# A change to a kernel

A Trainium2 kernel in raw Bass. Each change is traced through the code before it is run; then its result is given, and at the end why.

## The inputs

The reference program's inputs, by name, type and shape:

~~~text
L0_attn_x: float32 [4, 512, 128]
L0_attn_W_dq: float32 [64, 128]
L0_attn_W_uq: float32 [128, 64]
L0_attn_W_dkv: float32 [64, 128]
L0_attn_W_uk: float32 [128, 64]
L0_attn_W_uv: float32 [128, 64]
L0_attn_W_o: float32 [128, 128]
L0_ffn_router_w: float32 [128, 8]
L0_ffn_w0_kernel: float32 [8, 128, 688]
L0_ffn_w1_kernel: float32 [8, 128, 688]
L0_ffn_wo_kernel: float32 [8, 688, 128]
L1_attn_Wq: float32 [128, 128]
L1_attn_Wk: float32 [128, 128]
L1_attn_Wv: float32 [128, 128]
L1_attn_Wo: float32 [128, 128]
L1_attn_bo: float32 [128]
L1_ffn_Wr1: float32 [128, 32]
L1_ffn_br1: float32 [32]
L1_ffn_Wr2: float32 [32, 8]
L1_ffn_br2: float32 [8]
L1_ffn_Ws1: float32 [128, 512]
L1_ffn_bs1: float32 [512]
L1_ffn_Ws2: float32 [512, 128]
L1_ffn_bs2: float32 [128]
L1_ffn_We1: float32 [8, 128, 512]
L1_ffn_be1: float32 [8, 512]
L1_ffn_We2: float32 [8, 512, 128]
L1_ffn_be2: float32 [8, 128]
~~~

## The kernel

This version passes the check below. Parts that the changes do not touch are left out, as marked.

~~~python
from contextlib import ExitStack
import concourse.bass as bass
from concourse import mybir
F32 = mybir.dt.float32
F32R = mybir.dt.float32r
BF16 = mybir.dt.bfloat16
ALU = mybir.AluOpType
ACT = mybir.ActivationFunctionType
AX = mybir.AxisListType.X
P = 128
BATCH, SEQ, C = 4, 512, 128
TOK = BATCH * SEQ
TILES = TOK // P
# ... lines 14 to 16 left out
G, E = 8, 8
GTOK = TOK // G
CAP = (int(2.0 * GTOK / E) + 3) // 4 * 4
HID0 = 688
HCH = -(-HID0 // P)
HP = 8 * -(-HID0 // (8 * HCH))
HSZ = [min(HP, HID0 - HP * c) for c in range(HCH)]
SLOTS = E * CAP
SPLITS0 = HCH // 2
SPLIT_AT = {HCH - SPLITS0 + k: slice(2 * HP * k, min(2 * HP * (k + 1), HID0)) for k in range(SPLITS0)}
OUT0 = [2, 3, 4, 7]
DOWN0 = [4, 7]
TURN = [2, 4]
RING0 = 4
EP = SLOTS // P
HID1 = 512
ICH = HID1 // P
# ... lines 34 to 40 stand in the diff
HD = C // NH
KVL = 64
QUADS = NH // 4
UNITS = BATCH * QUADS
SCALE = float(HD) ** -0.5
NEG = -1e30
MROW = 3 * HD
MAXIMA = [(r, blocks) for r in range(4) for blocks in ((QT - 2, 0), (QT - 1,), (1,))]
NMAX = len(MAXIMA)
MAX_FIRST = [0, 2, 3, 5, 6, 8, 9, 10]
MAX_SECOND = {0: 1, 2: 4, 4: 7, 7: 11}
WEIGH = [(kt, q, q + (SEQ - P * kt) // 2) for kt in range(QT) for q in (P * kt, P * kt + (SEQ - P * kt) // 2)][:5]
WEIGH_LAST = [(QT - 2, SEQ - P, SEQ), (QT - 1, SEQ - P, SEQ)]
VW = 32
F1_LOADS = 6
EARLY = 4 * SLOTS // HID1
SPLIT_ORDER = [("up", e) for e in range(EARLY)] + [("router", 0)] + [("up", e) for e in range(EARLY, E1)] + \
# ... lines 58 to 66 left out
def constants():
# ... lines 68 to 83 left out
    part("q_lo")[:, 0] = np.where(lane // HD == 1, -1.0, 0.0)
    part("k_lo")[:, 0] = np.where(lane // HD == 2, -1.0, np.where((lane == MROW) | (lane == MROW + 1), 1.0, 0.0))
    part("k_one")[:, 0] = np.where((lane == MROW) | (lane == MROW + 1), 1.0, 0.0)
    return t
class Chain:
    def __init__(self, eng, sem):
        self.eng, self.sem, self.n, self.i, self.per = eng, sem, 0, None, 0
    def step(self, ins):
        self.need(self.mark(ins))
    def mark(self, ins):
        ins.then_inc(self.sem, 1)
        self.n += 1
        return self.n
    def need(self, n):
        self.eng.wait_ge(self.sem, n if self.i is None else self.i * self.per + n)
    def loop(self, i, per):
        self.i, self.per, self.start = i, per, self.n
# ... lines 101 to 104 left out
def program(nc, a, const, out):
    ctx = ExitStack()
    with ctx:
# ... lines 108 to 118 left out
        def const_part(name, rows=P):
            lo, hi = CONST_AT[name]
            return K[0:rows, lo:hi]
        IDENT, IOTA = const_part("ident"), const_part("iota")
# ... lines 123 to 131 left out
        X = sb("X", [P, TILES, C])
# ... lines 133 to 146 left out
        lg, ex, raw, eq, key, m1, rest, m2, place = [te("r_" + n) for n in
                                                   "lg ex raw eq key m1 rest m2 place".split()]
# ... lines 149 to 197 left out
        part, total = eo_f[:, TOK:TOK + 512], eo_f[:, TOK + 512:TOK + 1024]
        wT = eo_f[0:VW, TOK + 1024:TOK + 1024 + TOK // 2].bitcast(BF16)
        awk, at = {}, 0
        for n, rows, cols in (("dq", KVL, C), ("uq", C, KVL), ("dkv", KVL, C), ("uk", C, KVL), ("uv", C, KVL),
                              ("o", C, C), ("q1", C, C), ("k1", C, C), ("v1", C, C), ("o1", C, C),
                              ("uqT", KVL, C), ("woT0", C, C), ("mqT", C, C), ("keffT", KVL, C), ("veff", KVL, C), ("be1_rows", E1 * ICH, P), ("be2_rows", E1, C)):
            awk[n] = eo_f[0:rows, at:at + cols]
# ... lines 205 to 207 left out
        wq_rep = sb("wq_rep", [P, NH, 4, HD])
        wk_rep = sb("wk_rep", [P, NH, 4, HD])
# ... lines 210 to 222 left out
        prod = wide_part(0, 2 * NH * NH * HD).rearrange("p (s x) -> p s x", s=2)
        pvp = wide_part(4, 2 * NH * HD * NH).rearrange("p (s x) -> p s x", s=2)
# ... lines 225 to 228 left out
        vT_t = eo_f[:, 1024:1024 + 4 * C].rearrange("p (s d h) -> p s d h", s=4, d=HD)
        sc_t = eo_f[:, 1536:1536 + 4 * NH * NH].rearrange("p (s q k) -> p s q k", s=4, q=NH)
        pr_t = eo_f[:, 2560:2560 + 4 * NH * NH].rearrange("p (s q k) -> p s q k", s=4, q=NH)
        hmax, hsum, hrec = [sb(n, [P, 4, NH]) for n in ("hmax", "hsum", "hrec")]
        pvs = sb("pvs", [P, 2, NH, HD])
        heads_d = nc.dram_tensor("heads_d", (BATCH, NH, SEQ, HD), F32).ap()
        orec = sb("orec", [P, 16])
        otmp = sb("otmp", [P, 16, HD])
        prepared = [(uqT, KVL, C), (woT0, C, C), (wq_rep[:, :, 0:3, :], C, C), (mqT, C, C), (keffT, KVL, C), (veff, KVL, C),
                    (wk_rep[:, :, 0:3, :], C, C), (wv[:, :], C, C)] + \
                   [(wqkv[:, C * n:C * n + C], C, C) for n in range(3)] + \
                   [(woT1[:, :], C, C), (be1c[:, :, :].rearrange("p e c -> p (e c)"), P, E1 * ICH), (be2c[:, :], P, E1)]
        repeated = (2, 6)
        pairs = [ctx.enter_context(nc.psum_tensor(f"banks{n}", [P, 2, 512], F32)) for n in range(4)]
        B = [pairs[n // 2][:, n % 2, :] for n in range(8)]
        x_in, ident_in, const_in, aw_in, f0_in, f1_in, consts_up, zeros_up, x_out = [
            sem(n) for n in "x_in ident_in const_in aw_in f0_in f1_in consts_up zeros_up x_out".split()]
        vec_self, act_self, pool_self = sem("vec_self"), sem("act_self"), sem("pool_self")
        prep_ps, prep_sb = sem("prep_ps"), sem("prep_sb")
        ln = sems("ln", "var std xn xt_ps xt xl")
        split_h, split_l, d1_in = sem("split_h"), sem("split_l"), sem("d1_in")
        mx0 = sems("mx0", "w_in0 w_in1 wo_in0 wo_in1 wh wl oh ol m1 p1 m1c p2 gates gt cmb ei el hh rest")
        F0 = ("logits shifted ex disp disp_ps up gelu hid down eo eot_ps eot ct_ps ct out x")
# ... lines 252 to 258 stand in the diff
            s["half"] = half
            s["split"] = {3: 0, 5: 1}.get(half)
            s["pass"] = {0: 0, 2: 1}.get(half)
        def projected(n):
            return 2 + n if isinstance(n, int) and n < 6 else 6
        block = ctx.enter_context(nc.Block())
        def head_products(u, slot, q0, q1):
            n = q1 - q0
            q4 = qk_t[:, slot, 0:C].rearrange("p (q d) -> p q d", q=NH)[:, q0:q1, :].unsqueeze(2).to_broadcast([P, n, NH, HD])
            k4 = qk_t[:, slot, C:2 * C].rearrange("p (k d) -> p k d", k=NH).unsqueeze(1).to_broadcast([P, n, NH, HD])
            return prod[:, slot % 2, :].rearrange("p (q k d) -> p q k d", q=NH, k=NH)[:, q0:q1, :, :], q4, k4
        def expert_weights(n):
            which, e = SPLIT_ORDER[n]
            if which == "router":
                return wr1[:, :], wr1_h[:, :], wr1_l[:, :]
            if which == "up":
# ... lines 275 to 283 left out
        def _(sp):
            sp.dma_start(IDENT, const[:, 0:P]).then_inc(ident_in, 16)
# ... lines 286 to 330 left out
            def mixing(s):
                with sp.Fori(0, BATCH) as i:
                    for n in range(4):
                        sp.wait_ge(s["o"], 4 * i + n + 1)
                        sp.dma_start(heads_d[bass.ds(i, 1), :, P * n:P * n + P, :].rearrange("b h p d -> p (b h) d"),
                                     o_all[:, bass.ds(4 * i + n, 1), :].rearrange("p t (h d) -> p (t h) d", h=NH))\
                          .then_inc(s["o_out"], 16)
                    sp.wait_ge(s["o_out"], 64 * i + 64)
                    rows = heads_d[bass.ds(i, 1), :, :, :].rearrange("b h s d -> (b h s d)")
                    sp.dma_start(o_rows[:, bass.ds(4 * i, 4), :], rows.rearrange("(t p c) -> p t c", p=P, c=C))\
                      .then_inc(s["rows"], 16)
# ... lines 342 to 358 left out
        def _(pool):
# ... lines 360 to 365 left out
            def first_low(s):
                pool.wait_ge(mx0["wh"], SPLITS0 * (E * s["pass"] + 1))
                pool.tensor_tensor(w_l[0][:, :, :], w_f[0], w_h[:, :, :].bitcast(F32), ALU.subtract).then_inc(mx0["wl"], SPLITS0)
            def low_parts(s):
                def pair(i, last=False):
                    for n in range(2):
                        e = E * s["pass"] + 2 * i + n
                        for k, (rows, c) in enumerate(((HP, slice(0, HCH - 1)), (HSZ[-1], slice(HCH - 1, HCH)))):
                            pool.wait_ge(mx0["oh"], 2 * e + k + 1)
                            pool.tensor_tensor(wo_l[n][0:rows, c, :], wo_s[n][0:rows, c, :], wo_h[0:rows, n, c, :].bitcast(F32),
                                               ALU.subtract).then_inc(mx0["ol"], 1)
                        if not (last and n == 1):
                            gate(4 * i + 2 * n + 2, 1 - n)
                            for k, hc in enumerate(SPLIT_AT.values()):
                                pool.wait_ge(mx0["wh"], SPLITS0 * (e + 1) + k + 1)
                                pool.tensor_tensor(w_l[1 - n][:, :, hc], w_f[1 - n][:, :, hc], w_h[:, :, hc].bitcast(F32),
                                                   ALU.subtract).then_inc(mx0["wl"], 1)
                def gate(t, half):
                    rows = wide[:, bass.ds(t, 2), :].rearrange("p t (e c) -> p t e c", e=E)
                    dst = cmb[:, 2 * half:2 * half + 2, :].rearrange("p t (e c) -> p t e c", e=E)
                    pool.tensor_tensor(dst, rows, rest[:, bass.ds(t, 2), :].unsqueeze(3).to_broadcast([P, 2, E, CAP]), ALU.mult)\
# ... lines 387 to 392 left out
                pair(E // 2 - 1, last=True)
            def values(s):
                def fill(b, j):
                    pool.tensor_copy(va[j][:, :, :, 0:HD],
                                     vtok[:, bass.ds(4 * b, 4), 4 * HD * j:4 * HD * (j + 1)]
                                     .rearrange("p t (r d) -> p t r d", r=4)).then_inc(s["va"], 1)
                pool.wait_ge(s["v"], 4)
                for j in range(4):
                    ins = pool.memset(va[j][:, :, :, :], 0.0)
                ch.step(ins)
                for j in range(4):
                    pool.memset(va[j][:, :, :, HD:HD + 1], 1.0)
                for j in range(4):
                    fill(0, j)
                with pool.Fori(0, 3) as i:
                    for j in range(4):
                        pool.wait_ge(s["pv"], 4 * i + j + 1)
                        fill(i + 1, j)
            def mixing(s):
# ... lines 412 to 423 stand in the diff
                        pool.wait_ge(s["pv_free"], u - 1)
                    p4 = pr_t[:, j, :, :].unsqueeze(2).to_broadcast([P, NH, HD, NH])
                    v4 = vT_t[:, j, :, :].unsqueeze(1).to_broadcast([P, NH, HD, NH])
                    pool.tensor_tensor(pvp[:, j % 2, :].rearrange("p (q d k) -> p q d k", q=NH, d=HD), p4, v4, ALU.mult)\
                        .then_inc(s["pv"], 1)
                def step(u, j, first=False, last=False):
                    if not last:
# ... lines 431 to 437 stand in the diff
                    step(u, u)
                with pool.Fori(1, BATCH - 1) as i:
                    for n in range(4):
                        step(4 * i + n, n)
                for n in range(4):
                    step(12 + n, n, last=(n == 3))
                weigh(15, 3)
            def bias_row(s):
                pool.wait_ge(ln["xt"], BLOCKS * s["half"] + 1)
                pool.memset(h1[RH:RH + 1, :], 1.0).then_inc(s["ones_row"], 1)
            def split_weights():
                for n in range(SPLITS):
                    full, hi, lo = expert_weights(n)
                    pool.wait_ge(split_h, n + 1)
                    pool.tensor_tensor(lo, full, hi.bitcast(F32), ALU.subtract).then_inc(split_l, 1)
                pool.wait_ge(split_l, SPLITS)
            def mixture1(s):
                bias_row(s)
                for k in range(BLOCKS * ICH):
                    pool.wait_ge(s["silu"], k + 1)
                    pool.tensor_tensor(hid_l[:, k % RING, :], hid_f[:, k % RING, :],
                                       hid_h[:, k % RING, :].bitcast(F32), ALU.subtract).then_inc(s["rest_s"], 1)
                def add(i, e):
# ... lines 461 to 463 left out
                    if e == E - 1 and not (isinstance(i, int) and i == 0):
                        pool.wait_ge(s["out"], i)
                    pool.tensor_tensor(total if e == E - 1 else part, part, wout[:, e % 2, :], ALU.add).then_inc(s["sum"], 1)
                for e in range(1, E):
                    add(0, e)
                with pool.Fori(1, BLOCKS) as i:
                    for e in range(1, E):
                        add(i, e)
# ... lines 472 to 481 left out
        def _(act):
# ... lines 483 to 493 left out
            def high_weights(first, last):
                for n in range(first, last):
# ... lines 496 to 499 left out
            def take(k):
                dst, rows, cols = prepared[k]
                act.wait_ge(prep_ps, k + 1)
                src = B[k % 2][0:rows, 0:cols]
                if k in repeated:
                    src = src.rearrange("p (h d) -> p h d", h=NH).unsqueeze(2).to_broadcast([P, NH, 3, HD])
                act.activation(dst, src, ACT.Copy).then_inc(prep_sb, 1)
            def mixture0(s, first):
                norm(s)
                act.wait_ge(s["shifted"], 1)
                act.activation(ex[:, :, :], lg[:, :, :], ACT.Exp).then_inc(s["ex"], 1)
                act.activation(unused[:, :], IDENT[0:1, 0:1], ACT.Gelu_apprx_tanh)
# ... lines 512 to 530 left out
                def high(c, i, n, first, last):
                    if c < 2:
                        rows, cc = ((HP, slice(0, HCH - 1)), (HSZ[-1], slice(HCH - 1, HCH)))[c]
                        if c == 0:
                            act.wait_ge(mx0[f"wo_in{n}"], 32 * (i + 1) + 16 * E * s["pass"])
                        act.activation(wo_h[0:rows, n, cc, :], wo_s[n][0:rows, cc, :], ACT.Copy).then_inc(mx0["oh"], 1)
                    elif c == 2 and not (first and n == 0):
                        outputs(i if n else i - 1, 1 - n)
                    elif c in SPLIT_AT and not (last and n == 1):
# ... lines 540 to 543 left out
                def pair(i, first=False, last=False):
                    for n in range(2):
                        for c in range(HCH):
# ... lines 547 to 551 left out
                            high(c, i, n, first, last)
# ... lines 553 to 557 left out
                pair(E // 2 - 1, last=True)
# ... lines 559 to 568 left out
            def mixture1(s):
# ... lines 570 to 575 left out
                act.activation(ex[:, :, :], lg[:, :, :], ACT.Exp).then_inc(s["ex"], 1)
# ... lines 577 to 589 left out
                def expert(i, e):
                    for c in range(ICH):
                        hidden(BLOCKS * ICH + E * ICH * i + ICH * e + c, (ICH * e + c) % RING, e, c, c + 1 < ICH)
                        if c == 1:
                            act.wait_ge(s["wb_ps"], E * i + e + 1)
                            if not (isinstance(i, int) and i == 0 and e < 2):
# ... lines 596 to 608 left out
            def attention(s):
                norm(s)
                def hi(n, k):
                    act.wait_ge(s["a_full"], n + 1)
                    if isinstance(n, int) and 2 <= n < 6:
                        act.wait_ge(s["a_free"], n - 1)
                    act.activation(qk_hi[:, k, :], B[projected(n)], ACT.Identity, bias=(K_ONE if k else 0.0)).then_inc(s["a_hi"], 1)
                def max_hi(n, u, j):
                    act.wait_ge(s["a_full"], n + 1)
                    if not (isinstance(u, int) and u == 0):
                        act.wait_ge(s["nm_dma"], 32 * u)
                    act.activation(nm[:, 0, :], B[6][0:4, :], ACT.Identity, scale=-1.0).then_inc(s["nm_hi"], 1)
                def step(u, j, base, do):
                    n = base
                    for x in range(8):
                        kt, rp = x // 2, x % 2
                        q0 = P * kt
                        act.wait_ge(s["st"], 8 * u + x + 1)
                        act.activation(pt[:, kt, 2 * rp:2 * rp + 2, q0:SEQ], pairs[1 + rp][:, :, q0:SEQ],
                                       ACT.Exp, scale=SCALE).then_inc(s["exp"], 1)
                        if x in (0, 4) and "a" in do:
                            hi(n, x // 4)
                            n += 1
                        if x == 1 and "o" in do:
                            act.wait_ge(s["pv"], u)
                            act.activation(osb, B[7], ACT.Copy).then_inc(s["os"], 1)
                        if x == 2 and "m" in do:
                            max_hi(n, u + 1, (j + 1) % 4)
                            n += 1
# ... lines 638 to 642 left out
                    act.activation(vtok[:, 4 * q:4 * q + 4, :].rearrange("p t c -> p (t c)"), B[2 + q], ACT.Copy)\
                       .then_inc(s["v"], 1)
                step(0, 0, 7, "am")
                with act.Fori(0, 3) as i:
                    for n in range(4):
                        step(4 * i + 1 + n, (1 + n) % 4, 10 + 16 * i + 4 * n, "amo")
                step(13, 1, 58, "mo")
                norm_std(0, TILES - QT)
                step(14, 2, 60, "mo")
                step(15, 3, 62, "o")
                act.wait_ge(s["pv"], UNITS)
                act.activation(osb, B[7], ACT.Copy).then_inc(s["os"], 1)
                norm_std(TILES - QT, TILES)
            def mixing(s):
                norm(s)
                def evacuate(u, j):
# ... lines 659 to 665 stand in the diff
                       .then_inc(s["qkv"], 1)
                def exponentials(u, j):
                    act.wait_ge(s["sub"], u + 1)
                    act.activation(pr_t[:, j, :, :], sc_t[:, j, :, :], ACT.Exp, scale=SCALE).then_inc(s["ex"], 1)
                def turned(b):
                    act.wait_ge(s["ot_ps"], b + 1)
                    act.activation(o_T[:, :], B[6], ACT.Copy).then_inc(s["ot"], 1)
                for u in range(2):
                    evacuate(u, u)
                for u in range(5):
                    evacuate(u + 2, (u + 2) % 4)
                    exponentials(u, u % 4)
# ... lines 678 to 686 stand in the diff
                    exponentials(u, u % 4)
                    if u == 14:
                        norm_std(0, TILES - 8)
                turned(BATCH - 2)
                norm_std(TILES - 8, TILES - 4)
                turned(BATCH - 1)
                norm_std(TILES - 4, TILES)
            norm_std(0, TILES)
            mixture0(PH[0], True)
            attention(PH[1])
            mixture0(PH[2], False)
            mixture1(PH[3])
            mixing(PH[4])
            mixture1(PH[5])
        @block.vector
        def _(dve):
            ch = Chain(dve, vec_self)
            def bc(col, n=E):
                return col.unsqueeze(2).to_broadcast([P, TILES, n])
            def bce(row):
                return row.unsqueeze(1).to_broadcast([P, TILES, E])
            def tables():
                dve.wait_ge(ident_in, 16)
                dve.wait_ge(const_in, 32)
                dve.tensor_copy(ident_b[:, :], IDENT)
# ... lines 712 to 716 left out
            def norm_stats(t0, t1):
# ... lines 718 to 725 left out
                dve.tensor_scalar(std[:, t0:t1], mv[:, t0:t1, 1], EPS, None, ALU.add).then_inc(ln["var"], 1)
            def norm_apply(t0, t1, part):
                dve.wait_ge(ln["std"], part)
                ch.step(dve.reciprocal(rstd[:, t0:t1], std[:, t0:t1]))
                for t in range(t0, t1):
                    dve.tensor_scalar(XN[:, t, :], X[:, t, :], mv[:, t, 0:1], rstd[:, t:t + 1], ALU.subtract, ALU.mult)\
                       .then_inc(ln["xn"], 1)
            def norm(s):
                for q in range(BLOCKS):
                    dve.wait_ge(ln["xt"], BLOCKS * s["half"] + q + 1)
                    cols = slice(512 * q, 512 * q + 512)
                    dve.tensor_tensor(XTL[:, cols], B[q % 2], XTH[:, cols].bitcast(F32), ALU.subtract)\
                       .then_inc(ln["xl"], 1)
            def softmax(s, bank):
                dve.wait_ge(s["logits"], 1)
                lps = bank[:, 0:TILES * E].rearrange("p (t e) -> p t e", e=E)
                ch.step(dve.tensor_reduce(top[:, :], lps, AX, ALU.max))
                dve.tensor_tensor(lg[:, :, :], lps, bc(top[:, :]), ALU.subtract).then_inc(s["shifted"], 1)
                dve.wait_ge(s["ex"], 1)
                ch.step(dve.tensor_reduce(sm[:, :], ex[:, :, :], AX, ALU.add))
                ch.step(dve.reciprocal(rs[:, :], sm[:, :]))
                ch.step(dve.tensor_tensor(raw[:, :, :], ex[:, :, :], bc(rs[:, :]), ALU.mult))
            def first_max(src, gate, one_hot):
                ch.step(dve.tensor_reduce(gate[:, :], src[:, :, :], AX, ALU.max))
                ch.step(dve.tensor_tensor(eq[:, :, :], src[:, :, :], bc(gate[:, :]), ALU.is_equal))
                ch.step(dve.tensor_tensor(key[:, :, :], eq[:, :, :], bce(REV), ALU.mult))
                ch.step(dve.tensor_reduce(km[:, :], key[:, :, :], AX, ALU.max))
                ch.step(dve.tensor_tensor(one_hot[:, :, :], key[:, :, :], bc(km[:, :]), ALU.is_equal))
            def kept(ps, one_hot):
                ch.step(dve.scalar_tensor_tensor(one_hot[:, :, :], ps, float(CAP), one_hot[:, :, :], ALU.is_lt, ALU.mult))
            def place_of(ps, one_hot, at):
                return dve.scalar_tensor_tensor(at[:, :, :], ps, 1.0, one_hot[:, :, :], ALU.add, ALU.mult)
            def mixture0(s, first):
# ... lines 759 to 765 left out
                ch.step(dve.scalar_tensor_tensor(rest[:, :, :], m1[:, :, :], 0.5, raw[:, :, :], ALU.is_lt, ALU.mult))
# ... lines 767 to 775 left out
                ch.step(dve.tensor_tensor(m2[:, :, :], m2[:, :, :], bc(some2[:, :]), ALU.mult))
# ... lines 777 to 780 left out
                dve.tensor_tensor(place[:, :, :], place[:, :, :], key[:, :, :], ALU.add).then_inc(mx0["gates"], 1)
                dve.wait_ge(mx0["gates"], s["pass"] + 1)
                def gate_table():
                    ch.step(dve.tensor_tensor(m1[:, :, :], m1[:, :, :], bc(gate1[:, :]), ALU.mult))
                    ch.step(dve.tensor_tensor(m2[:, :, :], m2[:, :, :], bc(gate2[:, :]), ALU.mult))
                    dve.tensor_tensor(rest[:, :, :], m1[:, :, :], m2[:, :, :], ALU.add).then_inc(mx0["gt"], 1)
                def low_inputs(g):
                    dve.wait_ge(mx0["ei"], G * s["pass"] + g + 1)
                    dve.tensor_tensor(ei_l[:, :, g, :], B[5 + g % 2].rearrange("p (e c) -> p e c", e=E),
                                      ei_h[:, :, g, :].bitcast(F32), ALU.subtract).then_inc(mx0["el"], 1)
                for t in range(TILES):
                    dve.tensor_tensor(wide[:, t, :].rearrange("p (e c) -> p e c", e=E),
                                      IOTA.unsqueeze(1).to_broadcast([P, E, CAP]),
                                      place[:, t, :].unsqueeze(2).to_broadcast([P, E, CAP]), ALU.is_equal).then_inc(s["disp"], 1)
# ... lines 795 to 799 left out
                with dve.Fori(0, E // 2) as i:
                    for n in range(2):
                        for c in range(HCH):
# ... lines 803 to 806 left out
                            dve.tensor_tensor(hid0_f[0:m, ring, :], hid0_f[0:m, ring, :], B[2 + c % 2][0:m, :], ALU.mult)\
                               .then_inc(s["hid"], 1)
                            dve.wait_ge(mx0["hh"], E * HCH * s["pass"] + k + 1)
                            dve.tensor_tensor(hid0_l[0:m, ring, :], hid0_f[0:m, ring, :], hid0_h[0:m, ring, :].bitcast(F32),
                                              ALU.subtract).then_inc(mx0["rest"], 1)
# ... lines 812 to 822 left out
            def add_half(s, q, ps):
                dve.wait_ge(s["out"], q + 1)
                xq = X[:, 4 * q:4 * q + 4, :].rearrange("p t c -> p (t c)")
                ins = dve.scalar_tensor_tensor(xq, ps, 0.5, xq, ALU.mult, ALU.add)
                ins.then_inc(s["x"], 1)
                dve.wait_ge(s["x"], q + 1)
            def mixture1(s):
# ... lines 830 to 832 left out
                ch.step(dve.scalar_tensor_tensor(rest[:, :, :], m1[:, :, :], -2.0, raw[:, :, :], ALU.mult, ALU.add))
                first_max(rest, gate2, m2)
                dve.tensor_tensor(e2t[:, :], gate2[:, :], gate1[:, :], ALU.subtract).then_inc(s["dlt"], 1)
                dve.wait_ge(s["e2"], 1)
                ch.step(dve.tensor_scalar(dent[:, :], e2t[:, :], 1.0, None, ALU.add))
                ch.step(dve.reciprocal(w1t[:, :], dent[:, :]))
                ch.step(dve.tensor_tensor(w2t[:, :], w1t[:, :], e2t[:, :], ALU.mult))
                ch.step(dve.tensor_tensor(m1[:, :, :], m1[:, :, :], bc(w1t[:, :]), ALU.mult))
                ch.step(dve.tensor_tensor(m2[:, :, :], m2[:, :, :], bc(w2t[:, :]), ALU.mult))
                ch.step(dve.tensor_tensor(rest[:, :, :], m1[:, :, :], m2[:, :, :], ALU.add))
                for n in range(WPARTS - 1):
                    ch.step(dve.tensor_copy(m1_b[:, :, :], rest[:, :, :]))
                    ch.step(dve.tensor_copy(wpad[:, :, E * n:E * n + E], m1_b[:, :, :]))
                    ch.step(dve.tensor_tensor(rest[:, :, :], rest[:, :, :], wpad[:, :, E * n:E * n + E], ALU.subtract))
                dve.tensor_copy(wpad[:, :, E * (WPARTS - 1):E * WPARTS], rest[:, :, :]).then_inc(s["wpad"], 1)
                for i in range(BLOCKS):
                    dve.wait_ge(s["down"], i + 1)
                    dve.tensor_scalar(shared[:, 512 * i:512 * i + 512], B[SHARED_BANK[i]], be2c[:, E:E1], None, ALU.add)\
                       .then_inc(s["shared"], 1)
                def low(i, e, c):
# ... lines 853 to 856 left out
                    dve.tensor_tensor(hid_l[:, k, :], hid_f[:, k, :], hid_h[:, k, :].bitcast(F32),
                                      ALU.subtract).then_inc(s["rest"], 1)
# ... lines 859 to 862 left out
                def weigh(i, e):
                    dve.wait_ge(s["down"], BLOCKS + E * i + e + 1)
                    dve.wait_ge(s["wb"], E * i + e + 1)
                    if e > 2 or not (isinstance(i, int) and i == 0) and e < 2:
                        dve.wait_ge(s["sum"], (E - 1) * i + e - 2 + (e < 2))
                    dve.scalar_tensor_tensor(wout[:, e % 2, :], B[6 + e % 2], be2c[:, e:e + 1], wb[:, e % 2, :],
                                             ALU.add, ALU.mult).then_inc(s["wout"], 1)
                    if e == 0:
                        if not (isinstance(i, int) and i == 0):
                            dve.wait_ge(s["sum"], (E - 1) * i)
                        dve.wait_ge(s["wout"], E * i + 1)
                        dve.tensor_tensor(part, wout[:, 0, :], shared[:, bass.ds(512 * i, 512)], ALU.add)
                def add_out(i):
                    dve.wait_ge(s["out"], i + 1)
                    xq = X[:, bass.ds(4 * i, 4), :].rearrange("p t c -> p (t c)")
                    dve.scalar_tensor_tensor(xq, B[5], 0.5, xq, ALU.mult, ALU.add).then_inc(s["x"], 1)
                def block(i, first=False, last=False):
                    for e in range(E):
                        nxt = (i, e + 1) if e + 1 < E else (i + 1, 0)
                        more = e + 1 < E or not last
# ... lines 883 to 891 left out
                        if last and s["half"] + 1 < len(PH):
# ... lines 893 to 904 left out
                block(BLOCKS - 1, last=True)
# ... lines 906 to 910 left out
            def attention(s):
                def split(n, u, j, k):
# ... lines 913 to 915 left out
                    dve.scalar_tensor_tensor(dst[j], qk_hi[:, k, :].bitcast(F32), lo, B[projected(n)], ALU.mult, ALU.add)\
                       .then_inc(s["a_free"], 1)
                def max_lo(n, u, j):
                    dve.wait_ge(s["nm_hi"], u + 1)
                    dve.scalar_tensor_tensor(nm[:, 1, :], B[6][0:4, :], -1.0, nm[:, 0, :].bitcast(F32),
                                             ALU.mult, ALU.subtract).then_inc(s["nm"], 1)
                    dve.wait_ge(s["nm"], u + 1)
                    dve.sem_inc(s["a_free"], 1)
                def maxima(u, j, g):
# ... lines 925 to 927 left out
                    for qt in blocks:
                        ins = dve.tensor_reduce(mx[:, j % 2, qt, r:r + 1], B[g % 2][:, at:at + P * (qt + 1)], AX, ALU.max)
                        at += P * (qt + 1)
                    ins.then_inc(s["mx"], 1)
                def heads_out(n, u):
                    dve.wait_ge(s["a_full"], n + 1)
                    if not (isinstance(u, int) and u == 0):
                        dve.wait_ge(s["heads"], u)
                    o = B[6].rearrange("p (k v) -> p k v", v=VW)
                    ch.step(dve.reciprocal(orec[:, :], o[:, :, HD]))
                    rec = orec[:, :].unsqueeze(2).to_broadcast([P, 16, HD])
                    dve.tensor_tensor(otmp[:, :, :], o[:, :, 0:HD], rec, ALU.mult).then_inc(s["a_free"], 1)
                def heads_add(n, u, b, j):
                    dve.wait_ge(s["a_free"], n + 1)
                    o4 = otmp[:, :, :].rearrange("p (t r) d -> p t (r d)", r=4)
                    cols = slice(4 * HD * j, 4 * HD * (j + 1))
                    xs = X[:, bass.ds(4 * b, 4), cols]
                    dve.tensor_tensor(xs, xs, o4, ALU.add).then_inc(s["heads"], 1)
                def step(u, b, j, base, do):
                    n = base
                    for x in range(8):
                        if "b" in do:
                            maxima(u + 2, (j + 2) % 4, MAX_FIRST[x])
                        if x == 7 and "o" in do:
                            heads_add(n - 1, u - 1, b if j else b - 1, (j + 3) % 4)
                        if x in (1, 5) and "a" in do:
                            split(n, u + 3, (j + 3) % 4, x // 4)
                            n += 1
                        if x == 3 and "m" in do:
                            max_lo(n, u + 1, (j + 1) % 4)
                            n += 1
                        if x == 6 and "o" in do:
                            heads_out(n, u - 1)
                            n += 1
                        if "b" in do and x in MAX_SECOND:
                            maxima(u + 2, (j + 2) % 4, MAX_SECOND[x])
# ... lines 964 to 974 left out
                with dve.Fori(0, 3) as i:
                    ch.loop(i, 4)
# ... lines 977 to 982 left out
                norm_stats(0, done)
                step(14, 3, 2, 60, "mo")
                norm_apply(0, done, parts)
                step(15, 3, 3, 62, "o")
                heads_out(63, UNITS - 1)
                heads_add(63, UNITS - 1, 3, 3)
                dve.wait_ge(s["heads"], UNITS)
                norm_stats(done, TILES)
                norm_apply(done, TILES, parts)
            def mixing(s):
                def outputs(u, j):
                    dve.wait_ge(s["pv"], u + 1)
                    p4 = pvp[:, j % 2, :].rearrange("p (q d k) -> p q d k", q=NH, d=HD)
                    dve.tensor_reduce(pvs[:, j % 2, :, :], p4, AX, ALU.add).then_inc(s["pv_free"], 1)
                def divide(u, j):
                    dve.wait_ge(s["pv_free"], u + 1)
# ... lines 999 to 1038 stand in the diff
                    ch.end(BATCH - 2)
                step(13, 1)
                dve.wait_ge(s["x"], BATCH - 2)
                norm_stats(0, TILES - 8)
                step(14, 2)
                norm_apply(0, TILES - 8, parts)
# ... lines 1045 to 1051 stand in the diff
                add_out(BATCH - 1)
                dve.wait_ge(s["x"], BATCH)
                norm_stats(TILES - 4, TILES)
                norm_apply(TILES - 4, TILES, parts)
            dve.wait_ge(x_in, 64)
            mixture0(PH[0], True)
            attention(PH[1])
            mixture0(PH[2], False)
            mixture1(PH[3])
            mixing(PH[4])
            mixture1(PH[5])
        @block.tensor
        def _(pe):
            pe.wait_ge(ident_in, 16)
            w = awk
            gives = [(0, None, w["uq"]), (0, None, w["o"]),
                     (1, w["dq"], uqT),
# ... lines 1069 to 1075 left out
            def give(k):
                need, lhsT, rhs = gives[k]
                _, rows, cols = prepared[k]
                if need > 0:
                    pe.wait_ge(prep_sb, need)
                o = B[k % 2][0:rows, 0:cols]
                if lhsT is None:
                    ins = pe.transpose(o, rhs, IDENT[0:rhs.shape[0], 0:rhs.shape[0]])
# ... lines 1084 to 1086 left out
            def norm(s):
                for t in range(TILES):
# ... lines 1089 to 1093 left out
                    ins = pe.transpose(B[(t // 4) % 2][:, P * (t % 4):P * (t % 4) + P], XN[:, t, :], IDENT)
# ... lines 1095 to 1102 left out
            def mixture0(s, first):
# ... lines 1104 to 1153 left out
                def pair(i, first=False):
                    for n in range(2):
                        xin = [v[:, bass.ds(2 * i + n, 1), :, :].rearrange("p e g c -> p (e g c)") for v in (ei_h, ei_l)]
                        for c in range(HCH):
# ... lines 1158 to 1169 left out
                            if c in TURN:
                                k = TURN.index(c)
                                pe.wait_ge(mx0["cmb"], G * s["pass"] + 2 * i + n + 1)
                                for ep in range(EP):
                                    ins = pe.transpose(B[5 + k][:, P * ep:P * ep + P],
                                                       cmb[:, 2 * n + k, P * ep:P * ep + P], IDENT)
# ... lines 1176 to 1183 left out
                def slots_turn(g):
                    if g >= 2:
                        pe.wait_ge(s["eot"], g - 1)
                    for ep in range(EP):
                        ins = pe.transpose(B[g % 2][:, P * ep:P * ep + P], eo[:, g, 2 * ep:2 * ep + 2, :].rearrange("p e c -> p (e c)"), IDENT)
# ... lines 1189 to 1202 left out
            def mixture1(s):
# ... lines 1204 to 1217 left out
                def up(k, block, e, c):
                    if not (isinstance(k, int) and k < ICH):
# ... lines 1220 to 1241 left out
                for t in range(TILES):
                    if t % 4 == 0 and t >= 8:
                        pe.wait_ge(s["wt"], t // 4 - 1)
                    ins = pe.transpose(B[(t // 4) % 2][0:VW, P * (t % 4):P * (t % 4) + P], wpad[:, t, :], IDENT)
# ... lines 1246 to 1249 left out
                def up_next(i, e, c):
                    if c == 1 and not (isinstance(i, int) and i == 0 and e == 0):
# ... lines 1252 to 1256 left out
                def turn(i):
                    pe.wait_ge(s["sum"], (E - 1) * (i + 1))
                    if not (isinstance(i, int) and i == 0):
                        pe.wait_ge(s["x"], i)
                    for k in range(4):
                        ins = pe.transpose(B[5][:, P * k:P * k + P], total[:, P * k:P * k + P], IDENT)
                    ins.then_inc(s["out"], 1)
                def block(i, first=False, last=False):
                    for e in range(E):
                        for c in range(ICH):
                            if e + 1 < E:
                                up_next(i, e + 1, c)
                            elif not last:
# ... lines 1270 to 1282 left out
                block(BLOCKS - 1, last=True)
                turn(BLOCKS - 1)
            def attention(s):
# ... lines 1286 to 1288 left out
                def project(n, b, j, k):
                    if not (isinstance(n, int) and n < 6):
                        pe.wait_ge(s["a_free"], n)
                    w = (wq_rep, wk_rep)[k][:, 4 * j:4 * j + 4, :, :].rearrange("p r s d -> p (r s d)")
                    pe.matmul(B[projected(n)], w, XT[:, bass.ds(SEQ * b, SEQ)], start=True, stop=True).then_inc(s["a_full"], 1)
                def max_rows(n, u, j):
                    pe.wait_ge(s["a_free"], n)
                    pe.wait_ge(s["mx"], NMAX * (u + 1) + 1)
                    for qt in range(QT):
                        ins = pe.transpose(B[6][0:4, P * qt:P * qt + P], mx[:, j % 2, qt, :], IDENT)
                    ins.then_inc(s["a_full"], 1)
                def heads_turn(n, u):
                    pe.wait_ge(s["a_free"], n)
                    pe.wait_ge(s["os"], u + 1)
                    for qt in range(QT):
                        ins = pe.transpose(B[6][:, P * qt:P * qt + P], osb[:, P * qt:P * qt + P], IDENT)
# ... lines 1305 to 1324 left out
                def rows(u, j, g):
                    rows_mask(u, g)
                    rows_scores(j, g)
                def scores(u, j, x, beside=None):
                    kt, rp = x // 2, x % 2
                    q0 = P * kt
                    if not (isinstance(u, int) and u == 0 and x < 2):
                        pe.wait_ge(s["exp"], 8 * u + x - 1)
                    for k in range(2):
                        pe.matmul(pairs[1 + rp][:, k, q0:q0 + P], ident_b[:, :], mask_kq_b[:, :],
                                  start=True, stop=False, skip_group_check=True)
                    if beside is not None:
                        rows_scores(*beside)
                    for k in range(2):
                        r = 2 * rp + k
                        h = slice(32 * r, 32 * r + 32)
                        ins = pe.matmul(pairs[1 + rp][:, k, q0:SEQ], ks[j][h, P * kt:P * kt + P], qs[j][h, q0:SEQ],
                                        start=False, stop=True, skip_group_check=True)
                    ins.then_inc(s["st"], 1)
                def weigh(u, j, kt, q0, q1):
                    if kt == 0 and q0 == 0:
                        pe.wait_ge(s["va"], u + 1)
                        if not (isinstance(u, int) and u == 0):
# ... lines 1348 to 1352 left out
                    if kt == QT - 1:
                        ins.then_inc(s["pv"], 1)
                def step(u, b, j, base, do):
                    n = base
                    pe.wait_ge(s["a_free"], base)
                    pe.wait_ge(s["nm_dma"], 32 * (u + 1))
                    for x in range(8):
                        if "b" in do:
                            rows_mask(u + 2, MAX_FIRST[x])
                        scores(u, j, x, ((j + 2) % 4, MAX_FIRST[x]) if "b" in do else None)
                        if x == 0 and "a" in do:
                            project(n, b + 1 if j else b, (j + 3) % 4, 0)
                            n += 1
                        if x == 2 and "m" in do:
                            max_rows(n, u + 1, (j + 1) % 4)
                            n += 1
                        if x == 4 and "a" in do:
                            project(n, b + 1 if j else b, (j + 3) % 4, 1)
                            n += 1
                        if x == 6 and "o" in do:
                            heads_turn(n, u - 1)
                            n += 1
                        if "b" in do and x in MAX_SECOND:
                            rows(u + 2, (j + 2) % 4, MAX_SECOND[x])
                        if x < 2 and "o" in do:
                            weigh(u - 1, (j + 3) % 4, *WEIGH_LAST[x])
                        if x > 2:
                            weigh(u, j, *WEIGH[x - 3])
                for n in range(6):
                    project(n, 0, n // 2, n % 2)
                pe.wait_ge(s["a_free"], 2)
                for g in range(NMAX):
                    rows(0, 0, g)
# ... lines 1386 to 1391 left out
                for g in range(NMAX):
                    rows(1, 1, g)
# ... lines 1394 to 1400 left out
                step(15, 3, 3, 62, "o")
                for x in range(2):
                    weigh(UNITS - 1, 3, *WEIGH_LAST[x])
                heads_turn(63, UNITS - 1)
            def mixing(s):
                norm(s)
                def project(b):
                    pe.wait_ge(s["rows"], 16 * b + 16)
                    for k in range(4):
                        ins = pe.transpose(B[6][:, P * k:P * k + P], o_rows[:, 4 * b + k, :], IDENT)
                    ins.then_inc(s["ot_ps"], 1)
                    pe.wait_ge(s["ot"], b + 1)
                    if b > 0:
                        pe.wait_ge(s["x"], b)
                    for k in range(4):
                        o = B[7][:, P * k:P * k + P]
# ... lines 1417 to 1430 stand in the diff
            attention(PH[1])
            mixture0(PH[2], False)
            mixture1(PH[3])
            mixing(PH[4])
            mixture1(PH[5])
INPUTS = ["L0_attn_x", "L0_attn_W_dq", "L0_attn_W_uq", "L0_attn_W_dkv", "L0_attn_W_uk", "L0_attn_W_uv", "L0_attn_W_o",
          "L0_ffn_router_w", "L0_ffn_w0_kernel", "L0_ffn_w1_kernel", "L0_ffn_wo_kernel",
          "L1_attn_Wq", "L1_attn_Wk", "L1_attn_Wv", "L1_attn_Wo", "L1_attn_bo",
          "L1_ffn_Wr1", "L1_ffn_br1", "L1_ffn_Wr2", "L1_ffn_br2", "L1_ffn_Ws1", "L1_ffn_bs1", "L1_ffn_Ws2", "L1_ffn_bs2",
          "L1_ffn_We1", "L1_ffn_be1", "L1_ffn_We2", "L1_ffn_be2"]
def kernel(**inputs):
    import numpy as np
    import concourse.bacc as bacc
    from concourse.bass_utils import run_bass_kernel_spmd
    nc = bacc.Bacc("TRN2", target_bir_lowering=False, num_devices=1)
    arrays, args = {}, {}
# ... lines 1447 to 1456 left out
~~~

## The check

Each version is built for the chip and then run in the instruction-level simulator with its race detector on. The run must end, and the outputs must be finite and agree with the reference within bounds. A version can fail by a data race, a semaphore race, a deadlock, NaN or inf, wrong values, a read of memory that it has not written, or a refusal by the build. The simulator fills memory that was never written with NaN and refuses most reads of bytes that still belong to an earlier tile.

## Change 1, to the kernel above

~~~diff
--- before.py
+++ after.py
@@ -34,7 +34,7 @@
 E1 = E + 1
 RH = C // 4
 RING = 8
-POOL_HEADS = 5
+POOL_HEADS = 4
 WPARTS = 3
 SHARED_BANK = [6, 7, 5, 4]
 NH = 16
@@ -252,7 +252,7 @@
         F1 = ("ones_row h1_ps h1 logits shifted ex dlt e2 wpad wt_ps wt wb_ps wb up silu hi rest_s rest down shared "
               "wout sum out x")
         AT = ("v_ps v va a_full a_hi a_free mx_ps mx nm_hi nm nm_dma st exp pv os heads")
-        MX = "qkv_ps qkv prod max sub ex pv_free pv o o_out rows ot_ps ot out_ps x"
+        MX = "qkv_ps qkv prod made sc_ps sub ex pv_free pv o o_out rows ot_ps ot out_ps x"
         PH = [sems("f0a", F0), sems("at0", AT), sems("f0b", F0),
               sems("f1a", F1), sems("at1", MX), sems("f1b", F1)]
         for half, s in enumerate(PH):
@@ -412,12 +412,8 @@
                 def products(u, j):
                     pool.wait_ge(s["qkv"], u + 1)
                     if not (isinstance(u, int) and u < 2):
-                        pool.wait_ge(s["max"], u - 1)
+                        pool.wait_ge(s["sc_ps"], u - 1)
                     pool.tensor_tensor(*head_products(u, j, NH - POOL_HEADS, NH), ALU.mult).then_inc(s["prod"], 1)
-                def less_max(u, j):
-                    pool.wait_ge(s["max"], u + 1)
-                    m3 = hmax[:, j, :].unsqueeze(2).to_broadcast([P, NH, NH])
-                    pool.tensor_tensor(sc_t[:, j, :, :], sc_t[:, j, :, :], m3, ALU.subtract).then_inc(s["sub"], 1)
                 def weigh(u, j):
                     pool.wait_ge(s["ex"], u + 1)
                     if not (isinstance(u, int) and u < 2):
@@ -431,7 +427,6 @@
                         products(u + 1, (j + 1) % 4)
                     if not first:
                         weigh(u - 1, (j + 3) % 4)
-                    less_max(u, j)
                 products(0, 0)
                 step(0, 0, first=True)
                 for u in range(1, 4):
@@ -659,7 +654,7 @@
                     act.wait_ge(s["qkv_ps"], u + 1)
                     if not (isinstance(u, int) and u < 4):
                         act.wait_ge(s["pv"], u - 3)
-                        act.wait_ge(s["max"], u - 3)
+                        act.wait_ge(s["sub"], u - 3)
                     act.activation(qk_t[:, j, :], B[2 + j % 2][:, 0:2 * C], ACT.Copy)
                     act.activation(vT_t[:, j, :, :].rearrange("p d h -> p h d"),
                                    B[2 + j % 2][:, 2 * C:3 * C].rearrange("p (h d) -> p h d", h=NH), ACT.Copy)\
@@ -678,9 +673,9 @@
                 with act.Fori(0, BATCH - 2) as i:
                     for n in range(4):
                         evacuate(4 * i + n + 7, (n + 3) % 4)
-                        exponentials(4 * i + n + 5, (n + 1) % 4)
                         if n == 2:
                             turned(i)
+                        exponentials(4 * i + n + 5, (n + 1) % 4)
                 for u in range(13, TILES):
                     if u + 2 < TILES:
                         evacuate(u + 2, (u + 2) % 4)
@@ -999,40 +994,42 @@
                     r3 = hrec[:, j, :].unsqueeze(2).to_broadcast([P, NH, HD])
                     dve.tensor_tensor(o_all[:, bass.ds(u, 1), :].rearrange("p t (q d) -> p (t q) d", q=NH),
                                       pvs[:, j % 2, :, :], r3, ALU.mult).then_inc(s["o"], 1)
-                def step(u, j, score=True, total=True, out=True):
-                    summed = ch.n
+                def step(u, j, score=True, exps=True, out=True):
+                    last, summed = (j + 3) % 4, ch.n
                     if score:
                         dve.wait_ge(s["qkv"], u + 1)
-                        made = ch.mark(dve.tensor_tensor(*head_products(u, j, 0, NH - POOL_HEADS), ALU.mult))
+                        if not (isinstance(u, int) and u < 2):
+                            dve.wait_ge(s["sc_ps"], u - 1)
+                        dve.tensor_tensor(*head_products(u, j, 0, NH - POOL_HEADS), ALU.mult).then_inc(s["made"], 1)
+                    if exps:
+                        dve.wait_ge(s["sc_ps"], u)
+                        scores = B[4 + (j + 1) % 2][:, 0:NH * NH].rearrange("p (q k) -> p q k", q=NH)
+                        top_of = ch.mark(dve.tensor_reduce(hmax[:, last, :], scores, AX, ALU.max))
                     if out:
                         ch.need(summed)
                         inverse = ch.mark(dve.reciprocal(hrec[:, (j + 2) % 4, :], hsum[:, (j + 2) % 4, :]))
+                    if exps:
+                        ch.need(top_of)
+                        m3 = hmax[:, last, :].unsqueeze(2).to_broadcast([P, NH, NH])
+                        dve.tensor_tensor(sc_t[:, last, :, :], scores, m3, ALU.subtract).then_inc(s["sub"], 1)
+                    if out:
                         outputs(u - 2, (j + 2) % 4)
-                    if score:
-                        ch.need(made)
-                        dve.wait_ge(s["prod"], u + 1)
-                        p4 = prod[:, j % 2, :].rearrange("p (q k d) -> p q k d", q=NH, k=NH)
-                        reduced = ch.mark(dve.tensor_reduce(sc_t[:, j, :, :], p4, AX, ALU.add))
-                    if out:
                         ch.need(inverse)
                         divide(u - 2, (j + 2) % 4)
-                    if score:
-                        ch.need(reduced)
-                        dve.tensor_reduce(hmax[:, j, :], sc_t[:, j, :, :], AX, ALU.max).then_inc(s["max"], 1)
-                    if total:
+                    if exps:
                         dve.wait_ge(s["ex"], u)
-                        ch.mark(dve.tensor_reduce(hsum[:, (j + 3) % 4, :], pr_t[:, (j + 3) % 4, :, :], AX, ALU.add))
+                        ch.mark(dve.tensor_reduce(hsum[:, last, :], pr_t[:, last, :, :], AX, ALU.add))
                 def add_out(b):
                     dve.wait_ge(s["out_ps"], b + 1)
                     xq = X[:, bass.ds(4 * b, 4), :].rearrange("p t c -> p (t c)")
                     dve.tensor_tensor(xq, B[7], xq, ALU.add).then_inc(s["x"], 1)
-                step(0, 0, total=False, out=False)
+                step(0, 0, exps=False, out=False)
                 step(1, 1, out=False)
                 step(2, 2)
                 step(3, 3)
                 step(4, 0)
                 with dve.Fori(0, BATCH - 2) as i:
-                    ch.loop(i, 16)
+                    ch.loop(i, 12)
                     for n in range(4):
                         step(4 * i + n + 5, (n + 1) % 4)
                     add_out(i)
@@ -1045,7 +1042,7 @@
                 step(15, 3)
                 step(16, 0, score=False)
                 add_out(BATCH - 2)
-                step(17, 1, score=False, total=False)
+                step(17, 1, score=False, exps=False)
                 dve.wait_ge(s["x"], BATCH - 1)
                 norm_stats(TILES - 8, TILES - 4)
                 norm_apply(TILES - 8, TILES - 4, parts)
@@ -1417,14 +1414,29 @@
                         pe.matmul(o, o_T[:, P * k:P * k + P], woT1[:, :], start=True, stop=False)
                         ins = pe.matmul(o, ones[:, :], bo_r[:, :], start=False, stop=True)
                     ins.then_inc(s["out_ps"], 1)
-                for t in range(TILES):
+                def queries(t):
                     pe.wait_ge(ln["xt"], BLOCKS * s["half"] + t // 4 + 1)
                     if t >= 2:
                         pe.wait_ge(s["qkv"], t - 1)
                     pe.matmul(B[2 + t % 2][:, 0:3 * C], xt_tile(t), wqkv[:, :], start=True, stop=True)\
                       .then_inc(s["qkv_ps"], 1)
-                    if t in (9, 13):
-                        project((t - 9) // 4)
+                def scores(u):
+                    pe.wait_ge(s["prod"], u + 1)
+                    pe.wait_ge(s["made"], u + 1)
+                    if u >= 2:
+                        pe.wait_ge(s["sub"], u - 1)
+                    p4 = prod[:, u % 2, :].rearrange("p (x d) -> p x d", d=HD)
+                    for d in range(HD):
+                        ins = pe.matmul(B[4 + u % 2][:, 0:NH * NH], IDENT, p4[:, :, d], start=(d == 0), stop=(d == HD - 1))
+                    ins.then_inc(s["sc_ps"], 1)
+                queries(0)
+                queries(1)
+                for u in range(TILES):
+                    if u + 2 < TILES:
+                        queries(u + 2)
+                    scores(u)
+                    if u in (7, 11):
+                        project((u - 7) // 4)
                 project(BATCH - 2)
                 project(BATCH - 1)
             mixture0(PH[0], True)
~~~

### Trace

1. Hunks in order.
- `POOL_HEADS` 5 to 4: Pool makes query heads 12..15 of `prod`, Vector heads 0..11.
- `MX`: `max` is dropped, `made` and `sc_ps` are added.
- Pool `products`: the reuse wait becomes `sc_ps`; `less_max` and its call in `step` go.
- Act `evacuate`: the `max` wait becomes `sub`, same count `u - 3`.
- Act loop: `turned(i)` now precedes `exponentials`.
- Vector `step`: products with `made`; maximum and subtraction now taken for unit u-1 out of `B[4 + (j + 1) % 2]`; `ch.loop(i, 12)`; `step(0, 0)` and `step(17, 1)` drop `exps`.
- PE: `queries`, `scores` (8 identity matmuls into B[4]/B[5], `sc_ps`), and `project` after units 7 and 11.

2. Semaphores. Singles: 9 + 3 + 2, `ln` 6, split and `d1_in` 3, `mx0` 19, F0 16 twice, F1 24 twice, AT 16, MX 16. The sum is 154 against the 256 on the core, of which some are reserved. `max` keeps no user: the three waits on it in printed lines are all changed.

3. Operands of `scores`. `HD` is 128/16 = 8; one slot of `prod` is 16·16·8 = 2048 elements, viewed `p (x d)` with x = 256. `p4[:, :, d]` is 256 columns with step 8, and the output is 256 fp32 = 1 KiB, inside one 2 KiB bank. The first matmul of the group has `start=True`, as the Trainium skill's page on PSUM asks, and each unit has its own bank alternately. Vector reads one PSUM operand in the reduction and one in the subtraction (`m3` is in SBUF). All legal.

4. Is `prod` ordered? Slot u%2 is written by Vector (`made` u+1) and Pool (`prod` u+1); PE waits for both. Unit u writes the slot again after `sc_ps >= u - 1`, which is scores(u-2) complete, on both engines. For u = 2: `sc_ps >= 1`. Closed by `dve.wait_ge(s["sc_ps"], u - 1)` and its Pool twin.

5. Are B[4] and B[5] ordered? scores(u) overwrites the bank of unit u-2 after `sub >= u - 1`; sub number u-1 belongs to unit u-2, so its PSUM read is over. Unit u-1 read by Vector has the parity of j+1, which matches `4 + (j + 1) % 2`. Earlier users of B[5] (`add_out` in mixture1) precede X and hence the norm; scores(0) further waits for `made` from the same Vector queue. No collision is seen there.

6. Chain counts. Each full Vector step marks `top_of`, `inverse` and the `hsum` reduction: 3, and 4 steps give 12 = `per`. `summed` is `ch.n` on entry, after the previous step's `hsum` mark. In step 2 it covers `hsum` of unit 0; in step 17 it covers `hsum` of unit 15 from step 16. The counts hold.

7. Does `evacuate` still protect `qk_t`? Slot j for unit u was last read by unit u-4's products. `sub >= u - 3` is unit u-4's subtraction, issued by Vector in step(u-3), after its products in step(u-4); `pv >= u - 3` covers Pool. It holds.

8. Which step increments `sub`, and to what? step(0) has `exps=False`. step(1) subtracts for unit 0, count 1. step(k) gives count k. So unit u's subtraction happens in step(u+1). In the old code Vector's step(u) gave `max` u+1, and Pool then did `less_max(u)`, so `sub` u+1 needed nothing beyond step(u) on Vector. The subtraction has therefore moved one whole Vector step later.

9. Middle trips under that delay. Act at n = 2, i = 0: evacuate(9) needs queries(9), issued before scores(7), and `sub >= 6`, from step(6). turned(0) needs project(0), after scores(7): `prod` 8, `made` 8, `sub >= 6`. `made` 8 is at the top of step(7), and step(6) needs `ex >= 6`, exponentials(5), already issued. `rows` needs o(3), divided in step(5). Then exponentials(7) waits for `sub` 8 from step(8), which needs `sc_ps >= 8`, scores(7), done. `add_out(0)` follows step(8), and project(1) waits for `x >= 1` after scores(11). For i = 1 everything shifts by 4. The loop advances.

10. Last trips. Does any Vector instruction placed between step(u) and step(u+1) wait for something Act does only after exponentials(u)? The printed Vector tail is, in order:
`step(13, 1)`, `dve.wait_ge(s["x"], BATCH - 2)`, `norm_stats(0, TILES - 8)`, `step(14, 2)`, `norm_apply(0, TILES - 8, parts)`, `step(15, 3)`.
`norm_apply` begins with `dve.wait_ge(ln["std"], part)`.
The Act tail is `for u in range(13, TILES)`: `exponentials(u, u % 4)`, then `if u == 14: norm_std(0, TILES - 8)`.

11. With numbers: after step(14), `sub` stands at 14. Act does exponentials(13) (`sub >= 14`, passes), then exponentials(14) with `act.wait_ge(s["sub"], u + 1)`, that is 15. The fifteenth increment is in step(15), behind `norm_apply(0, TILES - 8, parts)` in Vector's stream. That waits for the std of tiles 0..7, which Act writes only in `norm_std(0, TILES - 8)`, behind exponentials(14). Act waits for Vector and Vector waits for Act.

12. Could the `std` wait be met earlier? The value of `parts` and the body of `norm_std` are in lines left out. But `norm_apply` takes the reciprocal of `std[:, 0:8]`, which this `norm_std` call writes, so in the passing version the wait had to cover exactly that call; a smaller count would leave the reciprocal unordered with the write. No other `norm_std` call stands in Act's mixing stream before exponentials(14). In the old order `sub` 15 came from Pool after step(14), which is why that sequence advanced.

13. Can another engine break it? Only Vector's subtraction increments `sub` now, `less_max` being gone. PE may reach scores(14) and even scores(15)'s waits, and Pool stops in weigh(14) waiting for `ex >= 15`; neither touches `std` or `sub`.

14. Remaining places. `project(2)` and `project(3)` come after scores(15), which also needs `made` 16 from step(15), so they too stop. The later `norm_apply` calls come after step(17) and would have no such crossing.

15. Weighing. Steps 3 to 7 show no race, bad operand or space fault in the new path, and the loop trips advance. The cycle in steps 10 to 12 is on program order and semaphore counts alone, so it occurs on every schedule: the forecast is a deadlock near the end of the mixing phase, Vector held at `ln["std"]` before step(15) and Act held at `sub >= 15`.

Verdict before the run: it deadlocks (chance of passing: 4 in 100).

### Result

The version deadlocked.

~~~text
DeadlockException: Deadlock detected!
simulate(): machine quiescent with 26 timeline(s) still parked — deadlock:
  core 0 I-10377: parked on SemWait { wait: SyncWait { sync_type: semaphore, id: 217, ant_name: Some("at1_made"), wait_mode: sem_ge_imm, wait_value: Some(16), wait_reg: None }, receive_overhead_ns: 12 }
  core 0 I-11686: parked on SemWait { wait: SyncWait { sync_type: semaphore, id: 223, ant_name: Some("at1_o"), wait_mode: sem_ge_reg, wait_value: None, wait_reg: Some("SP_tmp_284") }, receive_overhead_ns: 0 }
  core 0 I-2662: parked on SemWait { wait: SyncWait { sync_type: semaphore, id: 219, ant_name: Some("at1_sub"), wait_mode: sem_ge_imm, wait_value: Some(15), wait_reg: None }, receive_overhead_ns: 8 }
[cut]
~~~

## Trying a fix

Steps 10 to 12 found this: `at1_sub` 15 is Act's wait in `exponentials(14)`, and `at1_made` 16 is `scores(15)`. Vector's std wait is likely in the cut part. `norm_std(0, TILES - 8)` must precede `exponentials(14)`; moving it keeps Vector's order.

~~~diff
--- before.py
+++ after.py
@@ -681,5 +681,5 @@
                         evacuate(u + 2, (u + 2) % 4)
                     exponentials(u, u % 4)
-                    if u == 14:
+                    if u == 13:
                         norm_std(0, TILES - 8)
                 turned(BATCH - 2)
~~~

Act now writes the std of tiles 0..7 after `exponentials(13)`, which needs only `sub` 14 from step(14). The variance comes from `norm_stats`, before that step, so `norm_apply` can finish and step(15) can give `sub` 15. The number and order of the std increments stay. Later, `turned(BATCH - 2)` needs only `sub` 16 from step(16), ahead of `add_out(BATCH - 2)`. The remaining risk is a race or wrong values that the deadlock hid. Chance of passing: 87 in 100.

The patched version passed the check.

The run confirms that the cycle is gone and that the check finds no second fault behind it; the patched version was not run on a chip. The patch cures the fault and gives up no part of the change; Act only takes the std before `exponentials(14)`. "Must precede" is too strong: `norm_apply(0, TILES - 8, parts)` after `step(15, 3)` would also break the cycle. "`turned(BATCH - 2)` needs only `sub` 16" is false: it waits for `act.wait_ge(s["ot_ps"], b + 1)`, and the `sub` wait is in `exponentials(15)` ahead of it.

## Why change 1 failed

The deciding rule comes from the code: each queue runs in program order, so a wait whose increment stands behind an instruction that itself needs the waiting queue to go on can never be met. Before the change Pool's `less_max(14)` gave the increment after Vector's `step(14, 2)`, independently of the `norm_apply` that follows it. A chip would hang too, since the Trainium skill's page on debugging hangs names unsatisfiable waits as a cause; not run there.

The trace in hindsight. The forecast of a deadlock was right, and steps 8 and 10 to 12 decided it. The recount agrees: 154 semaphores, 3 marks in a full Vector step and 12 in a trip. Step 12 rested on left-out lines, the body of `norm_std` and the value of `parts`; the deadlock and the one-line repair bear out its inference. The patched version keeps the new products, matmuls and chain counts, so its pass also supports, in the simulator, the checks of steps 3 to 7. The trace named no second fault, and none showed.

To carry over. When a semaphore's increment moves to another engine or a step later, list every wait on it and check that no instruction before the new increment on that queue waits, directly or through another engine, for something the waiting engine does only afterwards, above all in unrolled tails where other work is interleaved.
